# A change to a kernel

A Trainium2 kernel in raw Bass. Each change is traced through the code before it is run; then its result is given, and at the end why.

## The inputs

From the reference program:

~~~python
kernel_name = 'mk_xattn_ffn_d4_seqx_r8_d59ff1'
~~~

The reference program's inputs, by name, type and shape:

~~~text
x: float32 [4, 256, 128]
ctx_1024: float32 [4, 64, 128]
fside_SxS2_0: float32 [256, 64]
mask_BxS_bf1: bool [4, 256]
L0_xattn_Wq: float32 [128, 128]
L0_xattn_Wk: float32 [128, 128]
L0_xattn_Wv: float32 [128, 128]
L0_xattn_Wo: float32 [128, 128]
L0_ffn_Wr: float32 [128, 8]
L0_ffn_W1: float32 [8, 128, 512]
L0_ffn_W2: float32 [8, 512, 128]
L1_xattn_fm_w: float32 [8, 8]
L1_xattn_fm_b: float32 [8]
L1_xattn_fc_w: float32 [128, 256]
L1_xattn_fc_b: float32 [128]
L1_ffn_gate_w: float32 [16, 128]
L1_ffn_Wg: float32 [16, 512, 128]
L1_ffn_Wu: float32 [16, 512, 128]
L1_ffn_Wd: float32 [16, 128, 512]
L1_ffn_Sg: float32 [256, 128]
L1_ffn_Su: float32 [256, 128]
L1_ffn_Sd: float32 [128, 256]
L2_xattn_W_q: float32 [128, 128]
L2_xattn_W_k: float32 [128, 128]
L2_xattn_W_v: float32 [128, 128]
L2_xattn_W_o: float32 [128, 128]
L2_ffn_Wr: float32 [128, 16]
L2_ffn_Wg: float32 [16, 128, 64]
L2_ffn_Wu: float32 [16, 128, 64]
L2_ffn_Wd: float32 [16, 64, 128]
L2_ffn_Sg: float32 [128, 128]
L2_ffn_Su: float32 [128, 128]
L2_ffn_Sd: float32 [128, 128]
L3_xattn_Wq: float32 [16, 128, 64]
L3_xattn_Wk: float32 [16, 128, 64]
L3_xattn_Wv: float32 [16, 128, 64]
L3_xattn_Wo: float32 [1024, 128]
L3_ffn_router_w: float32 [8, 128]
L3_ffn_gate_w: float32 [8, 352, 128]
L3_ffn_up_w: float32 [8, 352, 128]
L3_ffn_down_w: float32 [8, 128, 352]
~~~

## The kernel

This version passes the check below. Parts that the changes do not touch are left out, as marked.

~~~python
import math
from contextlib import ExitStack
import concourse.bass as bass
from concourse import mybir
ALU = mybir.AluOpType
ACT = mybir.ActivationFunctionType
AX = mybir.AxisListType
F32 = mybir.dt.float32
BF16 = mybir.dt.bfloat16
I32 = mybir.dt.int32
U8 = mybir.dt.uint8
P = 128
D = 128
TOK = 1024
T = TOK // P
B = 4
KEYS = 64
BK = B * KEYS
H = 16
PAIRS = H // 2
HALF = TOK // 2
# ... lines 22 to 25 left out
E = [8, 16, 16, 8]
CAP = [320, 128]
CREDIT = 2
# ... lines 29 to 32 left out
F3_UNIT = 2 * F3_I + 3 * 128
BLOCKS = 15
WMAX = 3 * 512
def build(nc, x_in, ctxT, fside, qmask, aw0, aw1, fmT, fmb, fcb, aw2, aw3,
          wr0, wr1, wr2, wr3, fw0, fw1, fw2, fw3, sh1, sh2, out):
    with ExitStack() as ctx:
        def sb(name, shape, dt=F32):
            return ctx.enter_context(nc.sbuf_tensor(name, shape, dt))
        sems = {}
        def S(name):
            if name not in sems:
                sems[name] = ctx.enter_context(nc.semaphore(name.replace(" ", "_")))
            return sems[name]
        bank = [ctx.enter_context(nc.psum_tensor(f"bank{i}", [P, 512], F32)) for i in range(8)]
# ... lines 47 to 53 left out
        neghalf = sb("neghalf", [P, T])
        ident = sb("ident", [P, P])
# ... lines 56 to 65 left out
        rev = sb("rev", [P, 16])
        zero_bf = sb("zero_bf", [P, 512], BF16)
# ... lines 68 to 96 left out
        PT = sb("PT", [P, 2, 2, 512])
# ... lines 98 to 102 left out
        table_try = sb("table_try", [P, 1])
# ... lines 104 to 130 left out
        rp = sb("rp", [P, T * 16])
        rq = sb("rq", [P, T * 16])
        rk = sb("rk", [P, T * 16])
        r1 = sb("r1", [P, T * 16])
        r2 = sb("r2", [P, T * 16])
# ... lines 136 to 150 left out
        hh = PT[:, :, :, :].rearrange("p a b n -> p (a b) n")
        yT = sb("yT", [P, 2, 512])
# ... lines 153 to 157 left out
        xgr = sb("xgr", [P, 4, D + 16])
# ... lines 159 to 165 stand in the diff
        small = [v.rearrange("p (t e c) -> p t e c", t=T, e=e) for v, e in ((kblk_bf[:, 1, 0:T * 8 * 16], 8), (lg_bf[:, 0, 0:T * P], 16))]
        large = [v.rearrange("p (t e c) -> p t e c", t=T, e=e) for v, e in ((kblk_bf[:, 0, 0:T * 8 * 24], 8), (kblk_bf[:, 0, :], 16))]
        b_num = lg_bf[:, 1, :].rearrange("p (t s k e c) -> p t s k e c", t=T, s=2, k=2, e=4)
        a_num = [v.rearrange("p (t e c) -> p t e c", t=T, e=16) for v in (kblk_bf[:, 1, 0:T * P], lg_bf[:, 1, 0:T * P])]
# ... lines 170 to 172 left out
        idx = sb("idx", [P, 16], I32)
        second = sb("second", [P, T * 8])
        tile_of = sb("tile_of", [P, T * 8])
# ... lines 176 to 180 left out
        spread0 = sb("spread0", [96, 2, 8, 16])
        empty = sb("empty", [P, 20])
        to_row = sb("to_row", [P, 20], I32)
        from_row = sb("from_row", [P, 20], I32)
        xgr0 = A_flat[:, 0:15 * (D + 8)].rearrange("p (b c) -> p b c", b=15)
        xgr0_last = kblk[:, 1, 0:5 * (D + 8)].rearrange("p (b c) -> p b c", b=5)
        def gathered0(rows, b, cols):
            return xgr0[rows, b, cols] if b < 15 else xgr0_last[rows, b - 15, cols]
# ... lines 189 to 191 left out
        ysum = lg[:, :, :, :].rearrange("p j h k -> p (j h k)").rearrange("p (c t d) -> p c t d", c=2, t=T)
        ident_bf = sb("ident_bf", [P, P], BF16)
        pair_of = sb("pair_of", [48, 8, 2, 64], BF16)
        gparts = sb("gparts", [P, T, 48], BF16)
# ... lines 196 to 202 stand in the diff
        rowd3 = nc.dram_tensor("rows3", (TOK, 2 * D), F32, kind="Internal").ap()
        slots = Vb[:, 0:BLOCKS * 2 * D].rearrange("p (b c) -> p b c", b=BLOCKS)
        rowpad = sb("rowpad", [P, D])
        yrows = lg[:, :, :, :].rearrange("p j h k -> p (j h k)")[:, 0:BLOCKS * P].rearrange("p (b d) -> p b d", b=BLOCKS)
# ... lines 207 to 214 left out
        num3 = kblk_bf[:, 1, 0:T * 2 * BLOCKS].rearrange("p (t k b) -> p t k b", t=T, k=2)
# ... lines 216 to 221 left out
        eoff = sb("eoff", [P, BLOCKS], I32)
# ... lines 223 to 225 left out
        pos = sb("pos", [P, T], I32)
# ... lines 227 to 245 left out
        def _(sp):
# ... lines 247 to 265 left out
                sp.dma_start(unit_view(layer, slot), fw[layer][u]).then_inc(S(f"w_in{slot}"), 16)
# ... lines 267 to 279 stand in the diff
            sp.dma_start(rowd0_t[:, :, D:D + 8], rq[:, 0:NP[0]].rearrange("p (t e) -> p t e", t=T)).then_inc(S("rows_in"), 16)
# ... lines 281 to 285 left out
                load_weights(1, u, u)
# ... lines 287 to 298 stand in the diff
            sp.dma_start(rowd_t[:, :, D:D + 16], rq[:, :].rearrange("p (t e) -> p t e", t=T)).then_inc(S("rows_in"), 16)
            sp.wait_ge(S("x_shared"), 2)
            sp.dma_start(xd_t, x[:, :, :]).then_inc(S("x_stored"), 16)
# ... lines 302 to 306 left out
            for u in range(2):
# ... lines 308 to 314 stand in the diff
                sp.dma_start(ysum[:, 0, half, :], xd_odd_t[:, half, :]).then_inc(S(landed), 16)
            sp.wait_ge(S("attn_done"), 3)
            for e in range(5, 8):
                sp.dma_start(w3[:, e * F3_UNIT:(e + 1) * F3_UNIT], fw3[e]).then_inc(S("w3_in"), 16)
            for u in range(2, 8):
                sp.wait_ge(S("down2"), done_value(2, u - 2))
                load_weights(2, u, u % 2)
# ... lines 322 to 328 stand in the diff
            sp.dma_start(rowd3_t[:, :, 0:D], xn[:, :, :]).then_inc(S("rows_in"), 16)
            sp.wait_ge(S("out_done"), 16 * BLOCKS)
        @block.gpsimd
        def _(pool):
            step = [0]
            def chain(ins):
                ins.then_inc(S("pool_step"), 1)
                step[0] += 1
                pool.wait_ge(S("pool_step"), step[0])
            chain(pool.memset(neghalf[:, :], -0.5))
            chain(pool.memset(ident[:, :], 0.0))
            chain(pool.affine_select(out=ident[:, :], in_=ident[:, :], compare_op=ALU.not_equal, fill=1.0,
                                     base=0, pattern=[[-1, P]], channel_multiplier=1))
            chain(pool.memset(hm8[:, :], 1.0))
            chain(pool.affine_select(out=hm8[:, :], in_=hm8[:, :], compare_op=ALU.is_ge, fill=0.0,
                                     base=0, pattern=[[-8, 16]], channel_multiplier=1))
            pool.affine_select(out=hm8[:, :], in_=hm8[:, :], compare_op=ALU.is_ge, fill=0.0,
                               base=7, pattern=[[8, 16]], channel_multiplier=-1).then_inc(S("const"), 1)
            pool.wait_ge(S("const"), 1)
            def later_constants():
                pool.memset(rowpad[:, :], 0.0).then_inc(S("rowpad"), 1)
# ... lines 350 to 356 stand in the diff
                chain(pool.iota(blk_row[:, :], pattern=[[1, BLOCKS]], base=0, channel_multiplier=0, allow_small_or_imprecise_dtypes=True))
                chain(pool.memset(ones_row[:, :], 1.0))
                chain(pool.memset(zero_bf[:, :], 0.0))
                chain(pool.memset(ones_bf[:, :], 1.0))
                chain(pool.affine_select(out=tri_bf[:, :], in_=ones_bf[:, :], compare_op=ALU.is_ge, fill=0.0,
                                         base=0, pattern=[[1, P]], channel_multiplier=-1))
# ... lines 363 to 371 left out
                for m, nd in ((hm16, 16), (hm64, 64)):
                    nh = P // nd
                    chain(pool.memset(m[:, :], 1.0))
                    chain(pool.affine_select(out=m[:, :], in_=m[:, :], compare_op=ALU.is_ge, fill=0.0,
                                             base=0, pattern=[[-nd, nh]], channel_multiplier=1))
                    chain(pool.affine_select(out=m[:, :], in_=m[:, :], compare_op=ALU.is_ge, fill=0.0,
                                             base=nd - 1, pattern=[[nd, nh]], channel_multiplier=-1))
# ... lines 379 to 489 left out
        def _(pe):
# ... lines 491 to 581 left out
            def attention(layer):
# ... lines 583 to 637 left out
                for t in range(-2, T + 1):
# ... lines 639 to 653 left out
                        values(G0 + t - back, (t - back) % 2, (t - back) // 2)
# ... lines 655 to 661 stand in the diff
                pe.wait_ge(S("less"), 1)
# ... lines 663 to 824 left out
            def search(layer):
# ... lines 826 to 841 left out
                keep_busy(10, 0)
            def keep_busy(n, free):
                for _ in range(n):
                    pe.matmul(bank[free][:, :], zero_bf[:, 0:P], zero_bf[:, :], start=True, stop=True)
# ... lines 846 to 874 stand in the diff
# ... lines 875 to 895 left out
                def up(s):
                    e, m = divmod(s, 4)
                    if m == 0:
                        pe.wait_ge(S(f"w_in{e % 4}"), 16 * (e // 4 + 1))
                        pe.wait_ge(S("x_Tc"), e + 1)
                    if s >= 2:
                        pe.wait_ge(S("x_h"), s - 1)
                    cols = slice((e % 2) * CAP[0], (e % 2 + 1) * CAP[0])
                    pe.matmul(bank[s % 2][:, 0:CAP[0]], wring[:, e % 4, m * P:(m + 1) * P], xgT0[:, (e // 2) % 2, cols],
                              start=True, stop=True).then_inc(S("x_up"), 1)
                def down(s):
                    e, m = divmod(s, 4)
                    pe.wait_ge(S("x_h"), s + 1)
                    if m == 0 and e >= 2:
                        pe.wait_ge(S("yT0"), e - 1)
                    pe.matmul(bank[6 + e % 2][:, 0:CAP[0]], wring[:, e % 4, 512 + m * P:512 + (m + 1) * P], hh[:, s % 4, 0:CAP[0]],
                              start=(m == 0), stop=(m == 3)).then_inc(S("x_down"), 1)
# ... lines 913 to 935 left out
            def experts2():
                open_sums()
                def up(q, wg, wu, u):
                    r, cols = q % 2, slice((q % 2) * 512, (q % 2 + 1) * 512)
                    pe.wait_ge(S("h2"), q + (CREDIT - 1))
                    pe.matmul(bank[2 * r][:, :], wg, xnT[:, cols], start=True, stop=True)
                    if u is not None:
                        pe.matmul(bank[4 + r][:, :], pair_of[:, u, :, :].rearrange("p s m -> p (s m)"), gT3[:, cols],
                                  start=True, stop=True)
                    pe.matmul(bank[2 * r + 1][:, :], wu, xnT[:, cols], start=True, stop=True).then_inc(S("gu2"), 1)
                def down(q, wd):
                    pe.wait_ge(S("h2"), q + (CREDIT + 1))
                    pe.matmul(bank[6 + q % 2][:, :], wd, hh[:, q % 2, :], start=False, stop=False,
                              skip_group_check=True).then_inc(S("down2"), 1)
# ... lines 950 to 960 left out
                for q in range(2, 18):
# ... lines 962 to 965 left out
# ... lines 966 to 978 stand in the diff
                    mm = pe.matmul(bank[4][:, 0:2 * BLOCKS], in_block[:, t, :], num3[:, t].rearrange("p k b -> p (k b)"),
# ... lines 980 to 986 stand in the diff
                    k = b % 8
# ... lines 988 to 990 left out
                    pe.transpose(bank[b % 2][:, 0:P], slots[:, b, 0:P], ident[:, :]).then_inc(S("x_T"), 1)
                def up(b):
                    pe.wait_ge(S("x_Tc"), 24 + b + 1)
                    if b >= 2:
                        pe.wait_ge(S("x_sg"), 16 + b - 1)
                    pe.matmul(bank[2 + b % 2][:, 0:F3_I], x3T[:, b % 2, :], w3[:, bass.ds(base[b], F3_I)], start=True, stop=True)
                    if b >= 2:
                        pe.wait_ge(S("x_h"), 48 + b - 1)
                    pe.matmul(bank[4 + b % 2][:, 0:F3_I], x3T[:, b % 2, :], w3[:, bass.ds(base[b] + F3_I, F3_I)],
                              start=True, stop=True).then_inc(S("x_up"), 1)
# ... lines 1001 to 1007 left out
                def down(b):
                    pe.wait_ge(S("x_hTc"), 16 + b + 1)
                    if b:
                        pe.wait_ge(S("eo"), 36 + b)
                    for m in range(3):
                        mm = pe.matmul(bank[7][:, 0:D], hT3[:, b % 2, m * P:(m + 1) * P],
                                       w3[:, bass.ds(base[b] + (2 * F3_I + m * P), D)], start=(m == 0), stop=(m == 2))
                    mm.then_inc(S("x_down"), 1)
# ... lines 1016 to 1025 left out
            def shared1():
                def up(s, which):
                    m, n = s % 2, s // 2
                    if s >= 2:
                        pe.wait_ge(S("sg1") if which == 0 else S("h1"), s - 1)
                    mm = pe.matmul(bank[2 * m + which][:, :], sh1_sb[:, 2 * which + m, :], xnT[:, n * 512:(n + 1) * 512], start=True, stop=True)
                    if which == 1:
                        mm.then_inc(S("gu1"), 1)
                def down(t):
                    pe.wait_ge(S("h1"), 2 * (t // 4) + 2)
                    for m in range(2):
                        mm = pe.matmul(bank[6 + t // 4][:, (t % 4) * P:(t % 4 + 1) * P],
                                       hh[:, 2 * (t // 4) + m, (t % 4) * P:(t % 4 + 1) * P], sh1_sb[:, 4 + m, :],
                                       start=(m == 0), stop=(m == 1), skip_group_check=True)
                    if t % 4 == 3:
                        mm.then_inc(S("down1"), 1)
                return up, down
# ... lines 1043 to 1058 stand in the diff
                    return v[:, t].rearrange("p e c -> p (e c)")
                pe.wait_ge(S("large"), 2)
                pe.wait_ge(S("a_p"), 1)
# ... lines 1062 to 1068 stand in the diff
                pe.matmul(bank[4][:, 0:16], spread[:, :, :].rearrange("p a b -> p (a b)"), hm8[:, :], start=True, stop=True
                          ).then_inc(S("idx_mm"), 1)
                keep_busy(8, 0)
                def turn_in(e):
                    pe.wait_ge(S(f"gathered{e % 4}"), 16 * (3 - e % 2) + 16 * (e // 4 + 1))
                    pe.wait_ge(S("x_Tc"), 8 + e)
                    pe.transpose(bank[4][:, 0:P], xgr[:, e % 4, 0:D], ident[:, :]).then_inc(S("x_T"), 1)
# ... lines 1076 to 1103 left out
                for e in range(16):
                    turn_hidden(e)
                    if e + 1 < 16:
                        up_x(e + 1)
# ... lines 1108 to 1126 stand in the diff
                    if layer == 1:
# ... lines 1128 to 1132 left out
                    elif layer == 1:
                        experts1()
                    elif layer == 2:
# ... lines 1136 to 1144 stand in the diff
                return act.activation(dst, src, ACT.Copy)
# ... lines 1146 to 1150 left out
            def values0():
# ... lines 1152 to 1154 left out
                src = bank[3][:, :].rearrange("p (b c s n) -> p b c s n", b=B, c=PAIRS, s=2)
                for s in range(2):
                    copy(v[64 * s:64 * s + 64, :, :, s, 0:ND[0]], src[64 * s:64 * s + 64, :, :, s, :]).then_inc(S("v_sb"), 1)
            def prep(layer):
                nd = ND[layer]
                if layer == 2:
                    act.wait_ge(S("attn_done"), 2)
                    act.wait_ge(S("proj"), 11 + 1)
                    for r in range(2):
                        for s in range(2):
                            act.activation(kb2[:, :, r, s, :], bank[0][:, 0:BK].rearrange("p (b k) -> p b k", b=B), ACT.Copy,
                                           scale=hm4[:, 2 * r + s:2 * r + s + 1]).then_inc(S("projT"), 1)
# ... lines 1167 to 1172 left out
                    for r in range(2):
                        for half in range(2):
                            rows, c0 = slice(64 * half, 64 * half + 64), 16 * r + 8 * half
                            copy(vb2[rows, :, :, r, c0:c0 + 8], src[rows, :, :, r, half, :]).then_inc(S("v2"), 1)
# ... lines 1177 to 1278 left out
            def attention2():
# ... lines 1280 to 1286 left out
                for b in range(B):
                    if b >= 2:
                        act.wait_ge(S("o2_mm"), 4 + b - 1)
                    for i in range(4):
                        act.wait_ge(S("s2_mm"), 16 + 4 * b + i + 1)
                        act.activation(pe2[b % 2][:, i, :], bank[i][:, :], ACT.Exp, scale=SCALE[2]).then_inc(S("exp2"), 1)
                    if b + 2 < B:
                        query(b + 2)
            def normed(layer):
# ... lines 1296 to 1298 left out
                if layer < 3:
                    act.wait_ge(S("r_shift"), layer + 1)
                    act.activation(rl[:, 0:NP[layer]], rp[:, 0:NP[layer]], ACT.Exp).then_inc(S("r_exp"), 1)
            def gated(layer, func, q, s, k):
                act.wait_ge(S(f"h{layer}"), q + (CREDIT - 1))
                act.wait_ge(S(f"gu{layer}"), q + 1)
                act.activation(sg[0:k, s % 2, :], bank[2 * (s % 2)][0:k, :], func).then_inc(S(f"sg{layer}"), 1)
# ... lines 1306 to 1312 stand in the diff
                    if p >= 2:
# ... lines 1314 to 1317 left out
                for s in range(32):
# ... lines 1319 to 1324 left out
                    if s >= 4:
# ... lines 1326 to 1331 stand in the diff
                        act.wait_ge(S("h1"), s - 1)
                    act.activation(sg[:, s % 2, :], bank[2 * (s % 2)][:, :], ACT.Gelu).then_inc(S("sg1"), 1)
# ... lines 1334 to 1340 stand in the diff
                        act.wait_ge(S("x_up"), 32 + e - 1)
                    copy(xgT[:, e % 2, :], bank[4][:, 0:P]).then_inc(S("x_Tc"), 1)
                def gelu(e):
# ... lines 1344 to 1346 left out
                    act.activation(sg[:, e % 2, :], bank[e % 2][:, :], ACT.Gelu).then_inc(S("x_sg"), 1)
                def turned_hidden(e):
# ... lines 1349 to 1351 left out
                    copy(hh[:, 2 + e % 2, :], bank[5 + e % 2][:, :]).then_inc(S("x_hTc"), 1)
# ... lines 1353 to 1361 left out
            def experts2():
# ... lines 1363 to 1368 stand in the diff
                        act.wait_ge(S("x_up"), 48 + b - 1)
                    copy(x3T[:, b % 2, :], bank[b % 2][:, 0:P]).then_inc(S("x_Tc"), 1)
                def silu(b):
# ... lines 1372 to 1374 left out
                    act.activation(sg[:, b % 2, 0:F3_I], bank[2 + b % 2][:, 0:F3_I], ACT.Silu).then_inc(S("x_sg"), 1)
# ... lines 1376 to 1383 left out
                for b in range(BLOCKS):
                    turned_hidden(b)
                    if b + 1 < BLOCKS:
                        silu(b + 1)
                    if b + 2 < BLOCKS:
# ... lines 1389 to 1396 stand in the diff
            act.dma_start(ctx_sb[:, :], ctxT).then_inc(S("aw0_in"), 16)
            act.dma_start(aw0_sb[:, :, :], aw0).then_inc(S("aw0_in"), 16)
            act.wait_ge(S("const"), 1)
# ... lines 1400 to 1413 left out
        def _(dve):
            step = [0]
            def chain(ins):
                ins.then_inc(S("dve_step"), 1)
                step[0] += 1
                dve.wait_ge(S("dve_step"), step[0])
# ... lines 1420 to 1451 left out
                dve.tensor_scalar(sgn_i[:, :], chan_i[:, :], 3, 1, ALU.logical_shift_right, ALU.bitwise_and).then_inc(S("dve_step"), 1)
                dve.tensor_scalar(chan_i[:, :], chan_i[:, :], 15, None, ALU.bitwise_and).then_inc(S("dve_step"), 1)
# ... lines 1454 to 1661 left out
            def ev(t, layer):
                return t[:, 0:NP[layer]].rearrange("p (t e) -> p t e", t=T)
            def onehot_of_max(layer, src, dst):
                e = E[layer]
# ... lines 1666 to 1671 stand in the diff
                n, e = NP[layer], E[layer]
# ... lines 1673 to 1676 left out
                    setup()
# ... lines 1678 to 1690 stand in the diff
                    prob = ev(rq if layer == 1 else rp, layer)
                    chain(dve.tensor_tensor(prob, ev(rl, layer), rm[:, :].unsqueeze(2).broadcast_to([P, T, e]), ALU.mult))
# ... lines 1693 to 1703 stand in the diff
                if layer < 2:
# ... lines 1705 to 1711 left out
            def index_lists(layer):
# ... lines 1713 to 1717 left out
                def one_hots(dst, digit, c):
                    return dve.tensor_tensor(dst, digit.unsqueeze(3).broadcast_to([P, T, e, c]),
                                             num_i[:, 0:c].unsqueeze(1).unsqueeze(1).broadcast_to([P, T, e, c]), ALU.is_equal)
# ... lines 1721 to 1728 stand in the diff
                                                ev(tile_of, 0)[:, :, 4 * g:4 * g + 4].unsqueeze(3).broadcast_to([P, T, 4, 16]), ALU.mult)
                    ins.then_inc(S("num_t"), 1)
# ... lines 1731 to 1736 left out
                    dve.wait_ge(S("idx_mm"), 1)
# ... lines 1738 to 1749 stand in the diff
                                        hm8[:, :].unsqueeze(2).broadcast_to([P, 16, 16]), ALU.mult))
# ... lines 1751 to 1754 left out
                dve.tensor_scalar(idx[:, :], bank[4][:, 0:16], -1.0, None, ALU.add).then_inc(S("idx"), 1)
            def places():
                n = NP[3]
                dve.tensor_copy(oh_bf[:, :], rq[:, 0:n]).then_inc(S("chosen"), 1)
# ... lines 1759 to 1770 left out
                chain(dve.tensor_copy(pos[:, :], posf[:, :]))
                dve.tensor_scalar(slot_lo[:, :], pos[:, :], P - 1, None, ALU.bitwise_and)
                chain(dve.tensor_scalar(slot_hi[:, :], pos[:, :], 7, None, ALU.logical_shift_right))
# ... lines 1774 to 1780 stand in the diff
                    dve.tensor_tensor(in_block[:, tiles, :], of_slot[:, tiles].unsqueeze(2).broadcast_to([P, 4, P]),
                                      iota_row[:, :].unsqueeze(1).broadcast_to([P, 4, P]), ALU.is_equal).then_inc(S("num_t"), 1)
                mb = more[:, :].rearrange("p (b e) -> p b e", e=8)
                chain(dve.tensor_tensor(mb, upto[:, :].unsqueeze(1).broadcast_to([P, BLOCKS, 8]),
                                        blk_row[:, :].unsqueeze(2).broadcast_to([P, BLOCKS, 8]), ALU.is_le))
# ... lines 1786 to 1796 stand in the diff
                chain(dve.tensor_tensor(rest, src, parts[0], ALU.subtract))
                chain(dve.tensor_copy(parts[1], rest))
# ... lines 1799 to 1810 stand in the diff
            def search(layer):
                n, e = NP[layer], E[layer]
                cap = float(CAP[layer])
                gates = ev(rq, layer)
                chain(dve.memset(best[:, 0, 0:e, 0:1], 0.0))
                for i in range(DIGITS):
# ... lines 1817 to 1819 left out
                    dve.tensor_tensor(ind[:, :, 0:7 * e].rearrange("p t (e k) -> p t e k", k=7),
                                      gates.unsqueeze(3).broadcast_to([P, T, e, 7]),
                                      cand[:, 0:e, 1:8].bitcast(F32).unsqueeze(1).broadcast_to([P, T, e, 7]),
                                      ALU.is_ge).then_inc(S("compared"), 1)
# ... lines 1824 to 1831 left out
                dve.tensor_tensor(ev(tied, layer), gates, thr, ALU.is_equal).then_inc(S("tied"), 1)
# ... lines 1833 to 1837 left out
                if layer == 0:
                    chain(dve.tensor_tensor(fits[:, 0:n], fits[:, 0:n], above[:, 0:n], ALU.add))
                    dve.tensor_tensor(taken[:, 0:n], fits[:, 0:n], r1[:, 0:n], ALU.mult).then_inc(S("taken"), 1)
# ... lines 1841 to 1854 left out
            def gated_product(q):
# ... lines 1856 to 1858 left out
                dve.tensor_tensor(hh[:, 2 + r, :], bank[4 + r][:, :], sg[:, r, :], ALU.mult).then_inc(S("hg"), 1)
                dve.wait_ge(S("hg"), q - 1)
                dve.tensor_tensor(hh[:, r, :], bank[2 * r + 1][:, :], hh[:, 2 + r, :], ALU.mult).then_inc(S("h2"), 1)
            def experts0():
                def gate(k, p, rows, e, src, last=True):
                    dst = eo0[rows, 5 * (p % 2) + k, :]
                    ins = dve.tensor_scalar(dst, src[rows, :], gathered0(rows, 5 * p + k, slice(D + e, D + e + 1)), None, ALU.mult)
                    if last:
                        ins.then_inc(S("eo"), 1)
# ... lines 1868 to 1884 left out
                    gate(4, p, slice(0, P), e, bank[5][:, 2 * P:3 * P])
# ... lines 1886 to 1892 stand in the diff
            def experts1():
# ... lines 1894 to 1899 left out
                def finish(e):
                    dve.wait_ge(S("x_down"), 32 + e + 1)
# ... lines 1902 to 1907 stand in the diff
# ... lines 1908 to 1931 left out
            def add_out(layer):
                for c in range(2):
                    dve.wait_ge(S("f_out"), c + 1)
                    ins = dve.tensor_tensor(x[:, 4 * c:4 * c + 4, :], bank[c][:, :].rearrange("p (t d) -> p t d", t=4),
                                            x[:, 4 * c:4 * c + 4, :], ALU.add)
                    chain(ins)
                    half_stats(c)
# ... lines 1939 to 2026 left out
~~~

## The check

Each version is built for the chip and then run in the instruction-level simulator with its race detector on. The run must end, and the outputs must be finite and agree with the reference within bounds. A version can fail by a data race, a semaphore race, a deadlock, NaN or inf, wrong values, a read of memory that it has not written, or a refusal by the build. The simulator fills memory that was never written with NaN and refuses most reads of bytes that still belong to an earlier tile.

## Change 1, to the kernel above

~~~diff
--- before.py
+++ after.py
@@ -159,7 +159,10 @@
         sl_i = sb("sl_i", [P, 3, P], I32)
         num_i = sb("num_i", [P, 24], I32)
         tok_p1 = sb("tok_p1", [P, 1])
-        tile128 = sb("tile128", [P, T])
+        tok8 = sb("tok8", [P, 1])
+        tok16 = sb("tok16", [P, 1])
+        tile_no = sb("tile_no", [P, T])
+        tile_p1 = sb("tile_p1", [P, T])
         row8 = sb("row8", [P, 8])
         lg_bf = lg[:, :, :, :].bitcast(BF16).rearrange("p j h k -> p j (h k)")
         kblk_bf = kblk[:, :, :].bitcast(BF16)
@@ -196,7 +199,7 @@
         gT3 = sb("gT3", [48, TOK], BF16)
         pair_id = kblk[0:48, 0, :].rearrange("p (u s m) -> p u s m", u=8, s=2)
         rowd = nc.dram_tensor("rows1", (TOK, D + 16), F32, kind="Internal").ap()
-        rowd0 = nc.dram_tensor("rows0", (TOK, D + 8), F32, kind="Internal").ap()
+        rowd0 = nc.dram_tensor("rows0", (2 * TOK, D + 8), F32, kind="Internal").ap()
         yd = nc.dram_tensor("choices0", (2 * TOK, D), F32, kind="Internal").ap()
         xd = nc.dram_tensor("residual1", (TOK, D), F32, kind="Internal").ap()
         xd_odd = nc.dram_tensor("residual1_odd", (TOK, D), F32, kind="Internal").ap()
@@ -267,13 +270,13 @@
             for u in range(3):
                 load_weights(0, u, u)
             sp.wait_ge(S("rowpad"), 1)
-            sp.dma_start(yd.rearrange("(b p) d -> p b d", p=P), rowpad[:, :].unsqueeze(1).broadcast_to([P, 2 * T, D])
+            sp.dma_start(yd.rearrange("(p b) d -> p b d", p=P), rowpad[:, :].unsqueeze(1).broadcast_to([P, 2 * T, D])
                          ).then_inc(S("padded"), 16)
-            sp.dma_start(xd_odd.rearrange("(b p) d -> p b d", p=P), rowpad[:, :].unsqueeze(1).broadcast_to([P, T, D])
+            sp.dma_start(xd_odd.rearrange("(p b) d -> p b d", p=P), rowpad[:, :].unsqueeze(1).broadcast_to([P, T, D])
                          ).then_inc(S("padded"), 16)
             sp.wait_ge(S("attn_done"), 1)
             load_weights(0, 3, 3)
-            rowd0_t = rowd0.rearrange("(t p) c -> p t c", p=P)
+            rowd0_t = rowd0.rearrange("(p k t) c -> p k t c", k=2, t=T)[:, 0]
             sp.wait_ge(S("f_xn"), T)
             sp.dma_start(rowd0_t[:, :, 0:D], xn[:, :, :]).then_inc(S("rows_in"), 16)
             sp.wait_ge(S("probs"), 1)
@@ -287,12 +290,10 @@
             for p in range(2):
                 sp.wait_ge(S(f"sent{p}"), 2 * 5 * 16)
             for h in range(2):
-                for c in range(2):
-                    sp.dma_start(ysum[:, c, 4 * h:4 * h + 4, :],
-                                 yd[c * TOK + h * HALF:c * TOK + (h + 1) * HALF, :].rearrange("(t p) d -> p t d", p=P)
-                                 ).then_inc(S(f"y_in{h}"), 16)
-            rowd_t = rowd.rearrange("(t p) c -> p t c", p=P)
-            xd_t = xd.rearrange("(t p) d -> p t d", p=P)
+                sp.dma_start(ysum[:, :, 4 * h:4 * h + 4, :], yd.rearrange("(p c t) d -> p c t d", c=2, t=T)[:, :, 4 * h:4 * h + 4, :]
+                             ).then_inc(S(f"y_in{h}"), 16)
+            rowd_t = rowd.rearrange("(p t) c -> p t c", p=P)
+            xd_t = xd.rearrange("(p t) d -> p t d", p=P)
             sp.wait_ge(S("f_xn"), 2 * T)
             sp.dma_start(rowd_t[:, :, 0:D], xn[:, :, :]).then_inc(S("rows_in"), 16)
             sp.wait_ge(S("probs"), 2)
@@ -308,7 +309,7 @@
                 load_weights(2, u, u)
             for p in range(2):
                 sp.wait_ge(S(f"sent{p}"), 160 + 8 * 16)
-            xd_odd_t = xd_odd.rearrange("(t p) d -> p t d", p=P)
+            xd_odd_t = xd_odd.rearrange("(p t) d -> p t d", p=P)
             for h, landed in enumerate(("x_in", "x_back")):
                 half = slice(4 * h, 4 * h + 4)
                 sp.dma_start(x[:, half, :], xd_t[:, half, :]).then_inc(S(landed), 16)
@@ -322,7 +323,7 @@
             sp.wait_ge(S("down2"), done_value(2, 7))
             for e in range(5):
                 sp.dma_start(w3[:, e * F3_UNIT:(e + 1) * F3_UNIT], fw3[e]).then_inc(S("w3_in"), 16)
-            rowd3_t = rowd3.rearrange("(t p) c -> p t c", p=P)
+            rowd3_t = rowd3.rearrange("(p t) c -> p t c", p=P)
             sp.wait_ge(S("attn_done"), 4)
             sp.dma_start(rowd3_t[:, :, D:2 * D], x[:, :, :]).then_inc(S("rows_in"), 16)
             sp.wait_ge(S("f_xn"), 4 * T)
@@ -350,7 +351,10 @@
                 chain(pool.memset(zrow8[:, :], 0.0))
                 chain(pool.iota(num_i[:, :], pattern=[[1, 24]], base=0, channel_multiplier=0))
                 chain(pool.iota(tok_p1[:, :], pattern=[[1, 1]], base=1, channel_multiplier=1, allow_small_or_imprecise_dtypes=True))
-                chain(pool.iota(tile128[:, :], pattern=[[P, T]], base=0, channel_multiplier=0, allow_small_or_imprecise_dtypes=True))
+                chain(pool.iota(tok8[:, :], pattern=[[1, 1]], base=0, channel_multiplier=T, allow_small_or_imprecise_dtypes=True))
+                chain(pool.iota(tok16[:, :], pattern=[[1, 1]], base=0, channel_multiplier=2 * T, allow_small_or_imprecise_dtypes=True))
+                chain(pool.iota(tile_no[:, :], pattern=[[1, T]], base=0, channel_multiplier=0, allow_small_or_imprecise_dtypes=True))
+                chain(pool.iota(tile_p1[:, :], pattern=[[1, T]], base=1, channel_multiplier=0, allow_small_or_imprecise_dtypes=True))
                 chain(pool.iota(odd64[:, :].rearrange("p (q r) -> p q r", r=2), pattern=[[0, 4], [64, 2]], base=0, channel_multiplier=0,
                                 allow_small_or_imprecise_dtypes=True))
                 chain(pool.iota(k128[:, :], pattern=[[P, 8]], base=0, channel_multiplier=0, allow_small_or_imprecise_dtypes=True))
@@ -655,7 +659,7 @@
                     if layer != 3 and t >= 1:
                         project(G0 + t - 1, (t - 1) % 2)
             def attention1():
-                pe.wait_ge(S("y_in1"), 32)
+                pe.wait_ge(S("y_in1"), 16)
                 keep_busy(11, 7)
                 pe.wait_ge(S("projT"), 8)
                 pe.wait_ge(S("v_sb"), 2 + 8)
@@ -846,29 +850,6 @@
             def open_sums():
                 for c in range(2):
                     pe.matmul(bank[6 + c][:, :], zero_bf[:, 0:P], zero_bf[:, :], start=True, stop=False, skip_group_check=True)
-            def add_out(layer):
-                pe.wait_ge(S("f_yT"), 2)
-                for t in range(T):
-                    mm = pe.transpose(bank[t // 4][:, (t % 4) * P:(t % 4 + 1) * P],
-                                      yT[:, t // 4, (t % 4) * P:(t % 4 + 1) * P], ident[:, :])
-                    if t % 4 == 3:
-                        mm.then_inc(S("f_out"), 1)
-            def gated_steps(layer, steps, q0, wg, wu, wd, src, flag):
-                ns = len(steps)
-                def up(s):
-                    m, n, k = steps[s]
-                    r = s % 2
-                    pe.wait_ge(S(f"h{layer}"), q0 + (s + CREDIT - 1))
-                    pe.matmul(bank[2 * r][0:k, :], wg(m), src[:, n * 512:(n + 1) * 512], start=True, stop=True)
-                    pe.matmul(bank[2 * r + 1][0:k, :], wu(m), src[:, n * 512:(n + 1) * 512],
-                              start=True, stop=True).then_inc(S(f"gu{layer}"), 1)
-                def down(s):
-                    m, n, k = steps[s]
-                    pe.wait_ge(S(f"h{layer}"), q0 + (s + CREDIT + 1))
-                    mm = pe.matmul(bank[6 + n][:, :], wd(m)[0:k, :], hh[0:k, s % 2, :], start=False, stop=flag and s >= ns - 1,
-                                   skip_group_check=True)
-                    mm.then_inc(S(f"down{layer}"), 1)
-                return up, down
             def experts0():
                 pe.wait_ge(S("large"), 1)
                 pe.wait_ge(S("b_p"), 1)
@@ -966,13 +947,27 @@
                     up(q, w[:, 0:P], w[:, P:2 * P], u)
                     if q > 2:
                         down(q - 1, wring[:, ((q - 3) // 2) % 2, 2 * P:3 * P])
+                close_sum(0)
+                turn_sums(0)
                 down(17, wring[:, 1, 2 * P:3 * P])
+                close_sum(1)
+                turn_sums(1)
+            def close_sum(c):
+                pe.matmul(bank[6 + c][:, :], zero_bf[:, 0:P], zero_bf[:, :], start=False, stop=True, skip_group_check=True
+                          ).then_inc(S("f_sum"), 1)
+            def turn_sums(c):
+                pe.wait_ge(S("f_yT"), c + 1)
+                for t in range(4 * c, 4 * c + 4):
+                    mm = pe.transpose(bank[c][:, (t % 4) * P:(t % 4 + 1) * P],
+                                      yT[:, c, (t % 4) * P:(t % 4 + 1) * P], ident[:, :])
+                mm.then_inc(S("f_out"), 1)
             def experts3():
                 n = NP[3]
                 pe.wait_ge(S("chosen"), 1)
                 for t in range(T):
                     pe.matmul(bank[4][:, 0:8], ones_bf[:, :], oh_bf[:, t * 8:(t + 1) * 8], start=(t == 0), stop=(t == T - 1))
                 ranks(oh_bf, n, 8).then_inc(S("places"), 1)
+                keep_busy(8, 6)
                 for t in range(T):
                     if t % 4 == 0:
                         pe.wait_ge(S("num_t"), 2 + t // 4 + 1)
@@ -980,7 +975,8 @@
                                    start=(t == 0), stop=(t == T - 1))
                 mm.then_inc(S("tok_mm"), 1)
                 pe.wait_ge(S("block_experts"), 1)
-                base = [pe.value_load(eoff[0:1, h:h + 1], min_val=0, max_val=7 * F3_UNIT) for h in range(BLOCKS)]
+                _, base = nc.values_load_multi_w_load_instructions(eoff[0:1, 0:BLOCKS], engines=(mybir.EngineType.PE,),
+                                                                   min_val=0, max_val=7 * F3_UNIT)
                 pe.wait_ge(S("w3_in"), 16 * 8)
                 keep_busy(8, 6)
                 def turn_in(b):
@@ -1043,16 +1039,15 @@
             def shared1_first():
                 up, down = shared1()
                 pe.wait_ge(S("sh_in"), 32)
-                for s in range(2):
-                    up(s, 0)
-                    up(s, 1)
+                up(0, 0)
+                up(0, 1)
             def shared1_beside(i):
                 up, down = shared1()
-                if i < 4:
-                    up(2 + i // 2, i % 2)
-                elif i < 8:
-                    down(2 * i - 8)
-                    down(2 * i - 7)
+                if i < 6:
+                    up(1 + i // 2, i % 2)
+                else:
+                    down(2 * i - 12)
+                    down(2 * i - 11)
             def experts1():
                 out = bank[5][:, 0:256]
                 def ab(v, t):
@@ -1062,7 +1057,7 @@
                 for t in range(T):
                     pe.matmul(out, ab(a_num[0], t), ab(large[1], t), start=(t == 0), stop=False)
                 pe.wait_ge(S("num_t"), 2)
-                for t in range(1, T):
+                for t in range(T):
                     mm = pe.matmul(out, ab(a_num[1], t), ab(large[1], t), start=False, stop=(t == T - 1))
                 mm.then_inc(S("tok_mm"), 1)
                 pe.wait_ge(S("spread"), 2)
@@ -1108,19 +1103,15 @@
                     if e + 2 < 16:
                         turn_in(e + 2)
                     down_x(e)
-            def close_sums(layer):
-                for c in range(2):
-                    mm = pe.matmul(bank[6 + c][:, :], zero_bf[:, 0:P], zero_bf[:, :], start=False, stop=True, skip_group_check=True)
-                    mm.then_inc(S("f_sum"), 1)
             pe.wait_ge(S("const"), 1)
             for layer in range(4):
                 if layer in attn_layers:
                     prep(layer)
                     attention2() if layer == 2 else attention1() if layer == 1 else attention(layer)
                 if layer in route_layers():
+                    pe.wait_ge(S("const"), 2)
+                    keep_busy(8, 3)
                     pe.wait_ge(S("banks_free_a"), layer + 1)
-                    pe.wait_ge(S("const"), 2)
-                    keep_busy(5, 3)
                     normed(layer)
                     if layer == 0:
                         values3_first()
@@ -1136,9 +1127,6 @@
                         experts2()
                     else:
                         experts3()
-                    if layer == 2:
-                        close_sums(2)
-                        add_out(2)
         @block.scalar
         def _(act):
             def copy(dst, src):
@@ -1306,7 +1294,7 @@
             def experts0():
                 act.wait_ge(S("small"), 1)
                 for g in range(2):
-                    ins = act.activation(b_num[:, :, g, 0], small[0][:, :, 4 * g:4 * g + 4, :], ACT.Copy, scale=tok_p1[:, 0:1])
+                    ins = act.activation(b_num[:, :, g, 0], small[0][:, :, 4 * g:4 * g + 4, :], ACT.Copy, scale=tok16[:, 0:1])
                 ins.then_inc(S("b_p"), 1)
                 def turned_in(p, i):
                     act.wait_ge(S("x_T"), 2 * p + i + 1)
@@ -1326,6 +1314,7 @@
                         act.wait_ge(S("x_down"), s - 3)
                     act.activation(hh[:, s % 4, 0:CAP[0]], bank[s % 2][:, 0:CAP[0]], ACT.Relu).then_inc(S("x_h"), 1)
             def experts1():
+                act.activation(table_try[:, :], neghalf[:, 0:1], ACT.Gelu)
                 def gelu1(s):
                     act.wait_ge(S("gu1"), s + 1)
                     if s >= 2:
@@ -1334,7 +1323,7 @@
                 for s in range(4):
                     gelu1(s)
                 act.wait_ge(S("small"), 2)
-                act.activation(a_num[0], small[1], ACT.Copy, scale=tok_p1[:, 0:1]).then_inc(S("a_p"), 1)
+                act.activation(a_num[0], small[1], ACT.Copy, scale=tok8[:, 0:1]).then_inc(S("a_p"), 1)
                 def turned_in(e):
                     act.wait_ge(S("x_T"), 8 + e + 1)
                     if e >= 2:
@@ -1363,6 +1352,7 @@
                 for s in range(18):
                     gated(2, ACT.Silu, s, s, P)
             def experts3():
+                act.activation(table_try[:, :], neghalf[:, 0:1], ACT.Silu)
                 def turned_in(b):
                     act.wait_ge(S("x_T"), 24 + b + 1)
                     if b >= 2:
@@ -1389,8 +1379,9 @@
                         turned_in(b + 2)
             def add_out(layer):
                 for c in range(2):
-                    act.wait_ge(S("f_sum"), 2)
+                    act.wait_ge(S("f_sum"), c + 1)
                     copy(yT[:, c, :], bank[6 + c][:, :]).then_inc(S("f_yT"), 1)
+                act.activation(table_try[:, :], neghalf[:, 0:1], ACT.Exp)
             for name, n in (("at_s", 2), ("at_pt", 4), ("at_o", 2), ("at_y", 2), ("at_z", 0)):
                 if n:
                     act.sem_inc(S(name), n)
@@ -1666,6 +1657,9 @@
                 chain(dve.tensor_reduce(rm[:, :], src, AX.X, ALU.max))
                 chain(dve.tensor_tensor(ev(rk, layer), src, rm[:, :].unsqueeze(2).broadcast_to([P, T, e]), ALU.is_equal))
                 chain(dve.tensor_tensor(ev(rk, layer), ev(rk, layer), rev[:, 0:e].unsqueeze(1).broadcast_to([P, T, e]), ALU.mult))
+                first_of_marked(layer, dst)
+            def first_of_marked(layer, dst):
+                e = E[layer]
                 chain(dve.tensor_reduce(rm[:, :], ev(rk, layer), AX.X, ALU.max))
                 chain(dve.tensor_tensor(dst, ev(rk, layer), rm[:, :].unsqueeze(2).broadcast_to([P, T, e]), ALU.is_equal))
             def route(layer):
@@ -1678,13 +1672,21 @@
                 dve.wait_ge(S("router"), layer + 1)
                 z = bank[5 if layer < 3 else 2][:, 0:n].rearrange("p (t e) -> p t e", t=T)
                 if layer == 3:
-                    chain(dve.tensor_copy(ev(rp, 3), z))
-                    onehot_of_max(3, ev(rp, 3), ev(rq, 3))
+                    onehot_of_max(3, z, ev(rq, 3))
                     places()
                     return
                 else:
                     chain(dve.tensor_reduce(rm[:, :], z, AX.X, ALU.max))
                     dve.tensor_tensor(ev(rp, layer), z, rm[:, :].unsqueeze(2).broadcast_to([P, T, e]), ALU.subtract).then_inc(S("r_shift"), 1)
+                    if layer != 1:
+                        dve.wait_ge(S("r_shift"), layer + 1)
+                        best2 = ev(second if layer == 0 else rq, layer)
+                        chain(dve.scalar_tensor_tensor(out=ev(rk, layer), in0=ev(rp, layer), scalar=0.0,
+                                                       in1=rev[:, 0:e].unsqueeze(1).broadcast_to([P, T, e]), op0=ALU.is_ge, op1=ALU.mult))
+                        first_of_marked(layer, ev(r1, layer))
+                        chain(dve.scalar_tensor_tensor(out=r2[:, 0:n], in0=r1[:, 0:n], scalar=-1e30, in1=rp[:, 0:n], op0=ALU.mult, op1=ALU.add))
+                        onehot_of_max(layer, ev(r2, layer), best2)
+                        chain(dve.tensor_tensor(ev(r1, layer), ev(r1, layer), best2, ALU.add))
                     dve.wait_ge(S("r_exp"), layer + 1)
                     chain(dve.tensor_reduce(rr[:, :], ev(rl, layer), AX.X, ALU.add))
                     chain(dve.reciprocal(rm[:, :], rr[:, :]))
@@ -1693,11 +1695,6 @@
                     if layer == 1:
                         dve.sem_inc(S("probs"), 1)
                     else:
-                        onehot_of_max(layer, prob, ev(r1, layer))
-                        chain(dve.scalar_tensor_tensor(out=r2[:, 0:n], in0=r1[:, 0:n], scalar=-4.0, in1=rp[:, 0:n], op0=ALU.mult, op1=ALU.add))
-                        best2 = ev(second if layer == 0 else rq, layer)
-                        onehot_of_max(layer, ev(r2, layer), best2)
-                        chain(dve.tensor_tensor(ev(r1, layer), ev(r1, layer), best2, ALU.add))
                         chain(dve.tensor_tensor(rq[:, 0:n], r1[:, 0:n], rp[:, 0:n], ALU.mult))
                         if layer == 0:
                             dve.sem_inc(S("probs"), 1)
@@ -1721,8 +1718,8 @@
                 if layer == 0:
                     one_hots(small[0], lo, 16).then_inc(S("small"), 1)
                     one_hots(large[0], hi, 24).then_inc(S("large"), 1)
-                    chain(dve.scalar_tensor_tensor(out=ev(tile_of, 0), in0=ev(second, 0), scalar=float(TOK),
-                                                   in1=tile128[:, :].unsqueeze(2).broadcast_to([P, T, 8]), op0=ALU.mult, op1=ALU.add))
+                    chain(dve.scalar_tensor_tensor(out=ev(tile_of, 0), in0=ev(second, 0), scalar=float(T),
+                                                   in1=tile_p1[:, :].unsqueeze(2).broadcast_to([P, T, 8]), op0=ALU.mult, op1=ALU.add))
                     dve.wait_ge(S("small"), 1)
                     for g in range(2):
                         ins = dve.tensor_tensor(b_num[:, :, g, 1], small[0][:, :, 4 * g:4 * g + 4, :],
@@ -1738,12 +1735,12 @@
                     chain(dve.tensor_scalar(empty[:, :], bank[4][:, 0:20], 0.0, float(1 << 20), ALU.is_equal, ALU.mult))
                     chain(dve.scalar_tensor_tensor(out=to_row[:, :], in0=bank[4][:, 0:20], scalar=-1.0, in1=empty[:, :],
                                                    op0=ALU.add, op1=ALU.add))
-                    dve.tensor_scalar(from_row[:, :], to_row[:, :], TOK - 1, None, ALU.bitwise_and).then_inc(S("idx"), 1)
+                    dve.tensor_scalar(from_row[:, :], to_row[:, :], 2 * TOK - 1 - T, None, ALU.bitwise_and).then_inc(S("idx"), 1)
                     return
                 one_hots(small[1], hi, 8).then_inc(S("small"), 1)
                 one_hots(large[1], lo, 16).then_inc(S("large"), 1)
                 dve.wait_ge(S("small"), 2)
-                dve.tensor_tensor(a_num[1], small[1], tile128[:, :].unsqueeze(2).unsqueeze(3).broadcast_to([P, T, 16, 8]), ALU.mult
+                dve.tensor_tensor(a_num[1], small[1], tile_p1[:, :].unsqueeze(2).unsqueeze(3).broadcast_to([P, T, 16, 8]), ALU.mult
                                   ).then_inc(S("num_t"), 1)
                 dve.wait_ge(S("tok_mm"), 2)
                 chain(dve.tensor_tensor(own[:, :, :], bank[5][:, 0:256].rearrange("p (e b) -> p e b", e=16),
@@ -1774,7 +1771,7 @@
                 dve.tensor_copy(of_slot[:, :], slot_lo[:, :])
                 chain(dve.tensor_tensor(num3[:, :, 0], slot_hi[:, :].unsqueeze(2).broadcast_to([P, T, BLOCKS]),
                                         num_i[:, 0:BLOCKS].unsqueeze(1).broadcast_to([P, T, BLOCKS]), ALU.is_equal))
-                chain(dve.tensor_tensor(num3[:, :, 1], num3[:, :, 0], tile128[:, :].unsqueeze(2).broadcast_to([P, T, BLOCKS]), ALU.mult))
+                chain(dve.tensor_tensor(num3[:, :, 1], num3[:, :, 0], tile_no[:, :].unsqueeze(2).broadcast_to([P, T, BLOCKS]), ALU.mult))
                 chain(dve.tensor_scalar(num3[:, :, 0], num3[:, :, 0], tok_p1[:, 0:1], None, ALU.mult))
                 for h in range(2):
                     tiles = slice(4 * h, 4 * h + 4)
@@ -1786,11 +1783,13 @@
                 chain(dve.tensor_reduce(ebf[:, :], mb, AX.X, ALU.add))
                 dve.tensor_scalar(eoff[:, :], ebf[:, :], 7.0, float(F3_UNIT), ALU.min, ALU.mult).then_inc(S("block_experts"), 1)
                 dve.wait_ge(S("tok_mm"), 3)
-                chain(dve.tensor_copy(empty[:, 0:BLOCKS], bank[4][:, 0:BLOCKS]))
-                chain(dve.scalar_tensor_tensor(out=to_row[:, 0:BLOCKS], in0=bank[4][:, BLOCKS:2 * BLOCKS], scalar=-1.0,
-                                               in1=empty[:, 0:BLOCKS], op0=ALU.add, op1=ALU.add))
+                tok, tile = bank[4][:, 0:BLOCKS], bank[4][:, BLOCKS:2 * BLOCKS]
+                chain(dve.tensor_scalar(empty[:, 0:BLOCKS], tok, -1.0, float(T), ALU.add, ALU.mult))
+                chain(dve.tensor_tensor(to_row[:, 0:BLOCKS], tile, empty[:, 0:BLOCKS], ALU.add))
                 dve.tensor_scalar(from_row[:, 0:BLOCKS], to_row[:, 0:BLOCKS], TOK - 1, None, ALU.bitwise_and).then_inc(S("idx"), 1)
-                chain(dve.tensor_scalar(empty[:, 0:BLOCKS], empty[:, 0:BLOCKS], 0.0, float(1 << 20), ALU.is_equal, ALU.mult))
+                chain(dve.tensor_scalar(empty[:, 0:BLOCKS], tile, float(P), -1.0, ALU.mult, ALU.add))
+                chain(dve.tensor_tensor(empty[:, 0:BLOCKS], tok, empty[:, 0:BLOCKS], ALU.add))
+                chain(dve.tensor_scalar(to_row[:, 0:BLOCKS], tok, 0.0, float(1 << 20), ALU.is_equal, ALU.mult))
                 dve.tensor_tensor(to_row[:, 0:BLOCKS], to_row[:, 0:BLOCKS], empty[:, 0:BLOCKS], ALU.add).then_inc(S("pos"), 1)
             def split(src, rest, parts):
                 chain(dve.tensor_copy(parts[0], src))
@@ -1799,12 +1798,14 @@
                 chain(dve.tensor_tensor(rest, rest, parts[1], ALU.subtract))
                 chain(dve.tensor_copy(parts[2], rest))
             def shared1_beside(i):
-                if i in (0, 1, 4, 5):
-                    s = i if i < 2 else i - 2
+                if i % 2:
+                    s = i // 2
+                    if s == 4:
+                        return
                     dve.wait_ge(S("sg1"), s + 1)
                     dve.tensor_tensor(hh[:, s, :], bank[2 * (s % 2) + 1][:, :], sg[:, s % 2, :], ALU.mult).then_inc(S("h1"), 1)
-                elif i >= 8:
-                    c = i - 8
+            def add_shared1():
+                for c in range(2):
                     dve.wait_ge(S("down1"), c + 1)
                     dve.tensor_tensor(x[:, 4 * c:4 * c + 4, :], bank[6 + c][:, :].rearrange("p (t d) -> p t d", t=4),
                                       x[:, 4 * c:4 * c + 4, :], ALU.add).then_inc(S("x_shared"), 1)
@@ -1886,7 +1887,7 @@
                 dve.wait_ge(S("eo"), 20)
             def add_choices():
                 for h in range(2):
-                    dve.wait_ge(S(f"y_in{h}"), 32)
+                    dve.wait_ge(S(f"y_in{h}"), 16)
                     for c in range(2):
                         chain(dve.tensor_tensor(x[:, 4 * h:4 * h + 4, :], ysum[:, c, 4 * h:4 * h + 4, :], x[:, 4 * h:4 * h + 4, :], ALU.add))
                     half_stats(h)
@@ -1902,6 +1903,7 @@
                     if e >= 3:
                         dve.wait_ge(S(f"sent{(e - 3) % 2}"), 160 + 16 * ((e - 3) // 2 + 1))
                     dve.tensor_copy(eo[:, e % 3, :], bank[7][:, 0:D]).then_inc(S("eo"), 1)
+                add_shared1()
                 hidden(0)
                 for e in range(16):
                     if e + 1 < 16:
~~~

### Trace

1. Hunks in order.
 - Constants: `tile128` goes; `tok8`, `tok16`, `tile_no`, `tile_p1` come.
 - `rowd0` grows to 2*TOK rows.
 - SP: pad stores, `rowd0_t`, `rowd_t`, `xd_t`, `xd_odd_t` and `rowd3_t` take p-major rows; `y_in{h}` gets one DMA instead of two.
 - Pool: four iotas replace one.
 - PE: `y_in1` wait is 16; old `add_out`, `gated_steps`, `close_sums` go; `close_sum`/`turn_sums` enter `experts2`; `keep_busy(8, 6)` added in `experts3`; `base` comes from a multi-load; the shared1 schedule shifts; `range(T)` in `experts1`; `keep_busy(8, 3)` moves ahead of `banks_free_a`.
 - ACT: scales `tok16`/`tok8`, three `table_try` activations, `f_sum` wait c+1.
 - DVE: top-2 from shifted logits, new number arithmetic, layer 3 index arithmetic, `add_shared1` moved into `experts1`.

2. Layer 0 rows. The store row is 16p + t. The number is 16p + (t+1+8*second). In bf16, 16p reaches 2032 = 127*16 and 16 is the largest tile part, both exact. Minus 1 gives 16p + 8c + t, which `"(p c t) d -> p c t d"` reads back. `from_row` masks with 2047-8 = 2039, clearing bit 3: row 16p+t, written. An empty place gives 2^20-1, masked to 2039 = 16*127+7, also written. The gather's lines are left out, so its bounds cannot be tested here.

3. `y_in{h}`: each half now gets 16. The PE waits `y_in1` 16 and DVE waits `y_in{h}` 16. The full 16 means all data landed. Balanced.

4. Layer 1 rows. 8p is at most 1016 = 127*8, exact; `tile_p1` is 1..8. The sum minus 1 is 8p+t, matching `"(p t) c"`. Tile 0 now contributes 1, and the second loop is `range(T)`, so t=0 is included. An empty place still gives -1. `xd` and `xd_odd` use the same order for store and load. The values agree.

5. Top-2. `rp` holds z-max; `is_ge` 0 marks the maxima, times `rev`, then `first_of_marked`. `dve.wait_ge(S("r_shift"), layer + 1)` orders the `rp` write. `r2 = r1*-1e30 + rp` is finite and excludes the first. `rp` is overwritten by the probabilities only after `r_exp`, so ACT has read it. `rm` is rewritten after the `r_shift` wait. In layer 3 `z` is one PSUM input with SBUF `rm`, legal on DVE. Holds.

6. Shared1. PE first does up(0); i=0..5 do s=1,2,3; i=6..9 do down 0..7. DVE i=1,3,5,7 do s=0..3, and i=9 returns. Trips: DVE i=1 needs `sg1` 1, from gu1 1. PE i=3 needs `h1` 1, from DVE i=1. PE i=5 needs `h1` 2, from DVE i=3. DVE i=7 needs `sg1` 4, from PE i=5. PE i=8 needs `h1` 4, from DVE i=7. No cycle, if i runs 0..9 as the old `i - 8` for c=0,1 implies.

7. `add_shared1` later: does anything overwrite bank 6 or 7 first? `down_x` writes bank 7, and turned hidden values write `bank[5 + e % 2]`; both need DVE `hidden`, issued after `add_shared1`. The bank of `ranks` in the search tail is left out. SP waits `x_shared` 2, which depends on nothing later. No printed fault.

8. `experts2` end. `close_sum(0)` comes after down(16). ACT finishes its 18 gates without down(17), then copies bank 6 and raises `f_yT` to 1. Transposes into bank 0 are safe: ACT's gate 16 read of bank 0 is earlier in its queue. Then down(17) waits `h2` 20 (credit 2 plus 18), so DVE has finished bank 1 before `turn_sums(1)`. `f_out` still reaches 2. Clean.

9. Busy matmuls. `keep_busy(8, 3)` now writes bank 3 before `banks_free_a`. In layer 2 bank 3's last reader is the exp of i=3, whose result the output matmuls need, though their lines are hidden. Apart from `values0`, the other attention layers' bank 3 readers are left out. `keep_busy(8, 6)` follows `ranks`; its output bank is left out as well. Both stay open. `zero_bf` is covered by `const` 2, waited first. `table_try` reads `neghalf`, written before `const` 1. The multi-load reads `eoff` after `block_experts`; its builder rules are not shown.

10. Layer 3 arithmetic. `tok` is p+1 and `tile` is t. `empty = (tok-1)*8`, `to_row = tile + empty = 8p+t`, the row of `rowd3_t`. An empty place gives -8, and & 1023 is 1016, written. The output row is `tile*128 - 1 + tok` = 128t+p; empty gives -1 + 2^20. The values are right.

11. Who still reads bank 4 after `idx`? Formerly both bank 4 reads were chained before `from_row ... then_inc(S("idx"), 1)`, and later lines used only SBUF. Now after that increment come `tensor_scalar(empty, tile, ...)`, `tensor_tensor(empty, tok, empty, ...)` and `tensor_scalar(to_row, tok, 0.0, ...)`, with `tile, tok` in bank 4 columns 0:30. Only `pos` follows them.

12. Which PE write meets them? In `experts3`, `up(0)` writes `bank[4 + b % 2][:, 0:F3_I]`, bank 4. For b=0 it waits `x_Tc` 25 only; the `x_h` wait is for b >= 2. `x_Tc` 25 comes from ACT's copy, after `x_T` 25 from `turn_in(0)`, after the gather of block 0. That gather needs `from_row`, published by `idx`. PE's other waits, `block_experts` and `tok_mm`'s inputs, precede these reads. No printed wait of PE, ACT or SP requires the `pos` increment before `up(0)`. The Pool lines and lines 988 to 990 are left out; only a `pos` wait ahead of the gathers would close it, and `pos` is a separate increment from `idx`, guarding the final `to_row`.

13. Is time enough? The gather takes about two microseconds and three small DVE operations less, so values would likely be right. That is duration, not order. The Trainium skill's PSUM page wants PSUM guarded by semaphore per bank and quadrant, and here the same bytes are touched too.

14. Weighing: index arithmetic, semaphore counts and the split close all check. The ranked fault is the unordered pair on bank 4, DVE reads of `tok`/`tile` after `idx` against PE's `up(0)` write. Lesser ones are the early `keep_busy` writes to banks 3 and 6, undecided by the printed lines. The forecast is a data race reported in layer 3, with a pass possible if hidden Pool waits order the gather after `pos`.

Verdict before the run: it fails with a data race (chance of passing: 40 in 100).

### Result

The version failed with a data race.

~~~text
PsumBankConflict: PSUM bank conflict (core 0): PE WRITE(bank4) and the earlier DVE READ(bank4) both use PSUM bank 4, partitions 0-31, and nothing orders them: the earlier instruction is DVE instruction #748 and engine PE is only synchronized with DVE instructions through #745.
Prior Instruction I-6249 : DVE TensorScalarPtr wait:S[dve_step]>=303 out=[dt.int32@to_row_set:[[20, 128], [1, 15]]] in=[dt.float32@bank4_set:[[512, 128], [1, 15]], 0, 1048576] op0=AluOpType.is_equal reverse0=False op1=AluOpType.mult reverse1=False apply_transpose=False is_tensor_scalar_addr=False is_scalar_tensor_tensor=False is_tensor_tensor_scan=False negate_second_output=False  update:S[dve_step]++1
Current Instruction I-3229 :  PE Matmult out=[dt.float32@bank4_set:[[512, 128], [1, 352]]] in=[dt.float32@wbig_set:R[PE_tmp_3227][[10240, 128], [1, 352]], dt.float32@xaT_set:[[256, 128], [1, 128]]] start_tensor_calc=True stop_tensor_calc=True tile_size=(128, 128) tile_position=(0, 0)  update:S[x_up]++1
~~~

## Trying a fix

Steps 11 and 12 found it. DVE #748, the `is_equal` read of `tok`, follows `idx`, likely #745, PE's last synchronized point; the PE matmult is `up(0)` into bank 4. `idx` must follow all three late reads; using it needs no new PE wait and no guessed `pos` count.

~~~diff
--- before.py
+++ after.py
@@ -1787,8 +1787,9 @@
                 chain(dve.tensor_scalar(empty[:, 0:BLOCKS], tok, -1.0, float(T), ALU.add, ALU.mult))
                 chain(dve.tensor_tensor(to_row[:, 0:BLOCKS], tile, empty[:, 0:BLOCKS], ALU.add))
-                dve.tensor_scalar(from_row[:, 0:BLOCKS], to_row[:, 0:BLOCKS], TOK - 1, None, ALU.bitwise_and).then_inc(S("idx"), 1)
+                chain(dve.tensor_scalar(from_row[:, 0:BLOCKS], to_row[:, 0:BLOCKS], TOK - 1, None, ALU.bitwise_and))
                 chain(dve.tensor_scalar(empty[:, 0:BLOCKS], tile, float(P), -1.0, ALU.mult, ALU.add))
                 chain(dve.tensor_tensor(empty[:, 0:BLOCKS], tok, empty[:, 0:BLOCKS], ALU.add))
                 chain(dve.tensor_scalar(to_row[:, 0:BLOCKS], tok, 0.0, float(1 << 20), ALU.is_equal, ALU.mult))
+                dve.sem_inc(S("idx"), 1)
                 dve.tensor_tensor(to_row[:, 0:BLOCKS], to_row[:, 0:BLOCKS], empty[:, 0:BLOCKS], ALU.add).then_inc(S("pos"), 1)
             def split(src, rest, parts):
~~~

`chain` waits for `from_row` and every bank 4 read to complete before `sem_inc` raises `idx` by the same one. The gather, its transpose, the ACT copy and `up(0)` follow that increment, so the pair is ordered. `dve_step` counts itself, and nothing printed before `idx` depends on a later gather. The arithmetic is unchanged. What remains is a later fault in the expert loop or output that this race hid; the printed lines show none. Chance of passing: 88 in 100.

The patched version passed the check.

The run confirms the patch, which was not run on a chip. It cures the race: `idx` now follows every bank 4 read. It gives up the gather's overlap with three DVE operations. The forecast took it from left-out Pool lines that the gather waits for `idx`. "`idx` must follow all three late reads" is too strong: a wait before `up(0)` on a later increment would order them too.

## Why change 1 failed

The deciding rule is that of the Trainium skill's PSUM page: two engines' accesses to one bank and quadrant need a semaphore order. Before the change both bank 4 reads were chained ahead of the `idx` increment, and later lines used SBUF only.

On a chip a simultaneous access gives a collision error and bad data. The gather's roughly 2 µs would probably separate them, but nothing guarantees it, so harm is possible but unsettled.

The trace in hindsight. Steps 11 and 12 decided it. Recounted: mask 2039, empty row 2039, `h2` 20, `x_Tc` 25, -8 & 1023 = 1016. Step 12 rested on left-out Pool lines for the gather needing `idx` and for no `pos` wait ahead of it; the report fits both, and so does the pass of the patched version, which moves only the `idx` increment. Its "only a `pos` wait ahead of the gathers would close it" was too narrow: a PE wait for `pos` in the left-out lines 988 to 990, which come before `up(0)`, would have closed it too. The report shows that no such wait stood there.

Step 9's doubts about `keep_busy(8, 3)`, `keep_busy(8, 6)` and the multi-load drew no report, and step 2's bounds doubt raised no error. The patched version ran to the end and its outputs agreed with the reference, so the values that the failing run left untested held as well. Step 13's time gap did not excuse the pair.

To carry over. When a change moves reads of a PSUM bank past the semaphore increment that had followed them, trace which later write of that bank is released through that increment and whether any wait covers the moved reads.
